# A change to a kernel

A Trainium2 kernel in raw Bass for eight cores. Each change is traced through the code before it is run; then its result is given, and at the end why.

## The inputs

From the reference program:

~~~python
kernel_name = 'mk_adj_preln_d4_adj_r2_cc2d4e'
~~~

The reference program's inputs, by name, type and shape, before any split over the cores:

~~~text
x: float32 [8, 1024, 128]
adj: float32 [8, 1024, 1024]
L0_gnn_eps: float32 [1]
L0_gnn_W1: float32 [128, 256]
L0_gnn_b1: float32 [256]
L0_gnn_W2: float32 [256, 128]
L0_gnn_b2: float32 [128]
L1_gnn_W: float32 [128, 128]
L1_gnn_b: float32 [128]
L2_gnn_W_q: float32 [128, 128]
L2_gnn_W_k: float32 [128, 128]
L2_gnn_W_v: float32 [128, 128]
L2_gnn_W_e: float32 [8, 1]
L2_gnn_W_o: float32 [128, 128]
L3_gnn_W: float32 [4, 128, 128]
L3_gnn_w1: float32 [4, 128]
L3_gnn_b1: float32 [4]
L3_gnn_w2: float32 [4, 128]
L3_gnn_b2: float32 [4]
L3_gnn_alpha: float32 [4]
L3_gnn_bias: float32 [4, 128]
~~~

## The kernel

This version passes the check below. Parts that the changes do not touch are left out, as marked.

~~~python
from contextlib import ExitStack
import numpy as np
import concourse.bass as bass
from concourse import mybir
F32 = mybir.dt.float32
BF16 = mybir.dt.bfloat16
I32 = mybir.dt.int32
ALU = mybir.AluOpType
ACT = mybir.ActivationFunctionType
AX = mybir.AxisListType
P = 128
MASKED = -1.0e30
PENALTY = 1.0e9
LN_EPS = 1e-5
TINY = 1e-20
LEAK = 0.2
def graph_layers(nc, x_in, adj_rows, adj_cols, early_in, late_in, w3_rows_in, out, scratch, shifts, rho_row, sizes):
    _, T, D = x_in.shape
    N = T * P
    C1, H, H3 = sizes["hidden"] // P, sizes["heads"], sizes["gat_heads"]
    HD = D // H
    HALF = 512
    NH = N // HALF
    PARTS = 3
    KS = 6 * HD
    RING = 8
    SCALE = float(HD) ** -0.5
    HT = T // 2
    LN_ACT = T - 2
    WARM = (10, 14, 20, 14, 4, 18, 3)
    assert D == P and NH == 2 and H == 8 and T == 8 and H3 == 4
    uses, count = {}, [0] * 4
    def use(unit, *key):
        uses[key] = (unit, count[unit])
        count[unit] += 1
    use(0, "agg", 0)
# ... lines 37 to 50 left out
    DIRECT = 2
    MAX_UNITS = [2, 1] + [[2, 1, 0, 3][n % 4] for n in range(H * T - 2)]
    def max_order(h):
        return [0, 2, 3, 4, 1, 5, 6, 7] if h else list(range(T))
    for h in range(H):
        for i, t in enumerate(max_order(h)):
# ... lines 57 to 63 left out
    FOLDS = 6
    fold_order = []
    for h in range(H):
        fold_order += [(h - 1, 1), (h - 1, 2), (h, 0), (h - 1, 3), (h - 1, 4), (h - 1, 5)] if h else [(h, 0)]
    fold_order += [(H - 1, step) for step in range(1, FOLDS)]
    use(2, "pv", 0)
    use(3, "pv", 1)
    BLOCKS = [(j, g) for j in range(T) for g in range(2)]
    HG = H // 2
    for j, g in BLOCKS:
        for h in range(HG * g, HG * g + HG):
            use(h % 2, "score", j, h)
    for k in range(NH):
        use(k, "oN", k)
    for k in range(NH):
        use(2 + k, "oT", k)
    for k in range(NH):
        use(k, "wo", k)
    use(2, "hT", 3)
# ... lines 83 to 93 left out
    VW = P + 1
    ACC_W = VW + 1
    ACC_PARTS = [(0, 1, 2), (3, 4, 5), (6, 7)]
    with ExitStack() as ctx:
        def sb(name, shape, dt=F32):
            return ctx.enter_context(nc.sbuf_tensor(name, shape, dt))
        def sem(name):
            return ctx.enter_context(nc.semaphore(name))
        U = [ctx.enter_context(nc.psum_tensor(f"U{i}", [P, N], F32)) for i in range(4)]
        fields = {}
        def pack(tensor, widths):
            at = 0
            for name, width in widths.items():
                fields[name] = tensor[:, at:at + width]
                at += width
            assert at == tensor.shape[1]
# ... lines 110 to 121 left out
        identE = sb("identE", [P, P])
        takeB = identE[:, :].bitcast(BF16).rearrange("p (s n) -> p s n", s=2)
        u12 = sb("u12", [P, 2, H3])
        col = sb("col", [P, 64])
# ... lines 126 to 145 left out
        V_END = T * H3 * VW
# ... lines 147 to 154 left out
        misc = sb("misc", [P, 3 * N])
        parts = misc[:, :].bitcast(BF16).rearrange("p (s k n) -> p s k n", s=2, k=PARTS)
        va = sb("va", [P, T, H, 32])
        xin = sb("xin", [P, T, P])
# ... lines 159 to 166 left out
        RD = len(rd)
# ... lines 168 to 187 left out
        setup_dve = sem("setup_dve")
        u12_ready = sem("u12_ready")
        w3a_ready = sem("w3a_ready")
        rows_in = [sem(f"rows_in{i}") for i in range(T)]
        cols_in = [sem(f"cols_in{i}") for i in range(T)]
        adj_max = sem("adj_max")
        adj_sum = sem("adj_sum")
        plain_sum = sem("plain_sum")
        mask_ready = sem("mask_ready")
        x_based = sem("x_based")
        x_stored = sem("x_stored")
        out_ready = sem("out_ready")
        full = [sem(f"full{i}") for i in range(4)]
        free = [sem(f"free{i}") for i in range(4)]
        own_dve = sem("own_dve")
        passed = sem("passed")
        mneg_ready = sem("mneg_ready")
        ln_var = sem("ln_var")
        ln_rstd = sem("ln_rstd")
        ln_coef = sem("ln_coef")
        h_ready = sem("h_ready")
        h_rest = sem("h_rest")
        deg_ok = sem("deg_ok")
        deg_power = sem("deg_power")
        taken_out = sem("taken_out")
        q_part = sem("q_part")
        k_first = sem("k_first")
        k_part = sem("k_part")
        parts_out = sem("parts_out")
        k_head = sem("k_head")
        stacked = sem("stacked")
        folded = sem("folded")
        shift_out = sem("shift_out")
        shift_in = [sem(f"shift_in{c}") for c in range(2)]
        half_out = sem("half_out")
        ones_row = sem("ones_row")
        m0_ready = sem("m0_ready")
        pm_ready = sem("pm_ready")
        pm_used = sem("pm_used")
        weights = sem("weights")
        pv_half = sem("pv_half")
        tile_used = sem("tile_used")
        f2_part = sem("f2_part")
        rho_small = sem("rho_small")
        rho_clipped = sem("rho_clipped")
        rho_out = sem("rho_out")
        rho_in = [sem(f"rho_in{h}") for h in range(H3)]
        decays = sem("decays")
        d_ready = sem("d_ready")
        k_ready = sem("k_ready")
        hb_ready = sem("hb_ready")
        rd_ready = sem("rd_ready")
        mixed = sem("mixed")
# ... lines 241 to 246 left out
        def wait_full(eng, *key):
            u, n = uses[key]
            eng.wait_ge(full[u], n + 1)
            return U[u]
        def wait_free(*key):
            u, n = uses[key]
            nc.tensor.wait_ge(free[u], n + 1)
            return U[u]
        def wait_read(eng, *key):
            u, n = uses[key]
            eng.wait_ge(free[u], n + 2)
        def wait_fold(eng, h, step):
            eng.wait_ge(folded, fold_order.index((h, step)) + 1)
        def apart(eng):
            eng.sem_inc(passed, 1)
        def wait_normalised(eng, i, t):
            if t < LN_ACT:
                eng.wait_ge(h_ready, i * LN_ACT + t + 1)
            else:
                eng.wait_ge(h_rest, i + 1)
        def freed(ins, *key):
            return ins.then_inc(free[uses[key][0]], 1)
        def filled(ins, *key):
            return ins.then_inc(full[uses[key][0]], 1)
        E0 = T * H
        W0 = T * H + T
        def sums_of(h, part):
            u, at = (U[h % 2], (part[0] // 3) * HALF) if part[0] < 6 else (U[2], (h % 2) * HALF)
            return u[:, at:at + len(part) * ACC_W].rearrange("p (t c) -> p t c", c=ACC_W)[:, :, P]
        def acc_of(h, t):
            if t < 6:
                at = (t // 3) * HALF + (t % 3) * ACC_W
                return U[h % 2][:, at:at + VW]
            at = (h % 2) * HALF + (t - 6) * ACC_W
            return U[2][:, at:at + VW]
        @block.sync
        def _(sp):
            for k in range(2):
                c = slice(k * HT, (k + 1) * HT)
                sp.dma_start(xin[:, c, :], x_in[:, c, :]).then_inc(x_loaded[k], 16)
            sp.dma_start(early[:, :], early_in).then_inc(early_loaded, 16)
            for t in range(T):
                sp.dma_start(adjT[:, t, :], adj_cols[t]).then_inc(cols_in[t], 16)
            for t in range(T):
                sp.dma_start(adjN[:, t, :], adj_rows[t]).then_inc(rows_in[t], 16)
            sp.dma_start(late[:, :], late_in).then_inc(late_loaded, 16)
            sp.dma_start(ring[:, 2, :], w3_rows_in).then_inc(w3v_loaded, 16)
            for s in range(2):
                if s == 0:
                    sp.wait_ge(q_part, PARTS)
                else:
                    sp.wait_ge(k_first, 1)
                    sp.wait_ge(k_part, PARTS - 1)
                sp.dma_start(scratch[s].rearrange("k r n -> r k n"), parts[:, s, :, :]).then_inc(parts_out, 16)
            sp.wait_ge(parts_out, 32)
            for s, dst in ((0, qs), (1, ks)):
                src = scratch[s].rearrange("k (h d) n -> k d h n", h=H)
                order = (0, 0, 0, 1, 1, 2) if s == 0 else (0, 1, 2, 0, 1, 0)
                for i, k in enumerate(order):
                    sp.dma_start(dst[i * HD:(i + 1) * HD, :, :], src[k]).then_inc(stacked, 16)
            for c in range(2):
                wait_read(sp, "maxT", c)
                sp.dma_start(shifts[c * 4 * N:(c + 1) * 4 * N].rearrange("(k p) -> k p", p=P), mrow[:, c, :]).then_inc(shift_out, 16)
                sp.wait_ge(shift_out, 16 * c + 16)
                sp.dma_start(qs[KS:KS + 1, 4 * c:4 * c + 4, :].rearrange("a h n -> a (h n)"),
                             shifts[c * 4 * N:(c + 1) * 4 * N].unsqueeze(0)).then_inc(shift_in[c], 16)
            wait_read(sp, "rho")
            sp.dma_start(rho_row.rearrange("(k p) -> k p", p=P), rho_rows).then_inc(rho_out, 16)
            sp.wait_ge(rho_out, 16)
            for h in range(H3):
                sp.dma_start(rho[h], rho_row[h * N:(h + 1) * N].unsqueeze(0).to_broadcast([P, N])).then_inc(rho_in[h], 16)
            for k, part in enumerate(ACC_PARTS):
                c = slice(part[0], part[-1] + 1)
                sp.wait_ge(out_ready, k + 1)
                sp.dma_start(out[:, c, :], elu_total.rearrange("p (t d) -> p t d", t=T)[:, c, :]).then_inc(x_stored, 16)
            sp.wait_ge(x_stored, len(ACC_PARTS) * 16)
        @block.gpsimd
        def _(pool):
            nc.gpsimd.memset(ident[:, :], 0.0).then_inc(setup_pool, 1)
            nc.gpsimd.memset(one, 1.0).then_inc(setup_pool, 1)
            nc.gpsimd.memset(mhalf, -0.5).then_inc(setup_pool, 1)
            nc.gpsimd.memset(minus_one, -1.0).then_inc(setup_pool, 1)
            pool.wait_ge(setup_pool, 4)
            nc.gpsimd.affine_select(out=ident[:, :], in_=ident[:, :], compare_op=ALU.not_equal, fill=1.0,
                                    base=0, pattern=[[-1, P]], channel_multiplier=1).then_inc(setup_pool, 1)
            pool.wait_ge(setup_pool, 5)
            def norm(k, between=None):
                for half in range(2):
                    c = slice(half * HT, half * HT + HT)
                    pool.wait_ge(ln_var, 2 * k + half + 1)
                    nc.gpsimd.tensor_tensor(rstd[:, c], ve[:, c], mhalf[:, c], ALU.pow).then_inc(ln_rstd, 1)
                    if half == 0 and between:
                        between()
            def degree_power(k):
                c = slice(k * HT, (k + 1) * HT)
                pool.wait_ge(deg_ok, k + 1)
                nc.gpsimd.tensor_tensor(dpos[:, c], degc[:, c], mhalf[:, c], ALU.pow).then_inc(deg_power, 1)
            def penalised_bias(j):
                pool.wait_ge(cols_in[j], 16)
                if j:
                    pool.wait_ge(pm_ready, j)
                apart(pool)
                nc.gpsimd.tensor_scalar(m0[:, :], adjT[:, j, :], 0.0, MASKED, ALU.is_equal, ALU.mult).then_inc(m0_ready, 1)
                pool.wait_ge(m0_ready, j + 1)
                if j >= 2:
                    pool.wait_ge(pm_used, j - 1)
                s = (j % 2) * 2 * N
                nc.gpsimd.tensor_tensor(pm[:, s:s + N], m0[:, :], adjT[:, j, :], ALU.add)
                nc.gpsimd.tensor_tensor(pm[:, s + N:s + 2 * N], m0[:, :], adjT[:, j, :], ALU.subtract).then_inc(pm_ready, 1)
            norm(0)
            wait_normalised(pool, 0, LN_ACT - 1)
            wait_normalised(pool, 0, T - 1)
            nc.gpsimd.tensor_tensor(xin[:, :, :], xin[:, :, :], b2r.unsqueeze(1).to_broadcast([P, T, P]), ALU.add).then_inc(x_based, 1)
            penalised_bias(0)
            degree_power(0)
            norm(1, between=lambda: degree_power(1))
            penalised_bias(1)
            norm(2)
            for j in range(2, T):
                penalised_bias(j)
            wait_read(pool, "amax")
            pool.wait_ge(pm_ready, T)
            for j in range(T):
                nc.gpsimd.tensor_tensor(adjT[:, j, :], adjT[:, j, :], amT[:, :], ALU.subtract).then_inc(d_ready, 1)
            norm(3)
            pool.wait_ge(u12_ready, 1)
            wait_normalised(pool, 3, LN_ACT - 1)
            wait_normalised(pool, 3, T - 1)
            pool.wait_ge(pm_used, T)
            for t in range(T):
                nc.gpsimd.tensor_tensor(hb[:, t, :].rearrange("p (h d) -> p h d", h=H3), b3r,
                                        hN[:, t, :].unsqueeze(1).to_broadcast([P, H3, P]), ALU.add).then_inc(hb_ready, 1)
        @block.scalar
        def _(act):
            def normalise(k, src):
                for t in range(LN_ACT):
                    if t % HT == 0:
                        act.wait_ge(ln_coef, 2 * k + t // HT + 1)
                    nc.scalar.activation(hN[:, t, :], src[:, t, :], ACT.Relu, bias=nm[:, t:t + 1],
                                         scale=rstd[:, t:t + 1]).then_inc(h_ready, 1)
            def to_sbuf(dst, *key):
                u = wait_full(act, *key)
                freed(nc.scalar.activation(dst, u[:, :], ACT.Copy), *key)
            def to_sbuf_halves(dst, *key):
                u = wait_full(act, *key)
                nc.scalar.activation(dst[:, 0:HALF], u[:, 0:HALF], ACT.Copy).then_inc(half_out, 1)
                freed(nc.scalar.activation(dst[:, HALF:N], u[:, HALF:N], ACT.Copy), *key)
            def row_sum(t):
                act.wait_ge(rows_in[t], 16)
                nc.scalar.activation(dump, adjN[:, t, :], ACT.Copy, accum_out=asum[:, t:t + 1]).then_inc(plain_sum, 1)
                act.wait_ge(plain_sum, t + 1)
            def exp_sum(t):
                act.wait_ge(adj_max, t + 1)
                nc.scalar.activation(dump, adjN[:, t, :], ACT.Exp, bias=namax[:, t:t + 1],
                                     accum_out=esum[:, t:t + 1]).then_inc(adj_sum, 1)
                act.wait_ge(adj_sum, t + 1)
            def shift_row(c):
                u = wait_full(act, "maxT", c)
                freed(nc.scalar.activation(mrow[:, c, :], u[0:4 * T, 0:P], ACT.Copy), "maxT", c)
            normalise(0, xin)
            act.wait_ge(setup_pool, 5)
            nc.scalar.activation(ks[KS:KS + 1, :, :].rearrange("a h n -> a (h n)"), one[KS:KS + 1, :].to_broadcast([1, H * N]),
                                 ACT.Copy).then_inc(ones_row, 1)
            for t in range(3):
                row_sum(t)
            to_sbuf_halves(tmpT, "agg", 0)
            row_sum(3)
            act.wait_ge(early_loaded, 16)
            for c in range(C1):
                u = wait_full(act, "hid", c)
                freed(nc.scalar.activation(hid[:, c, :], u[:, :], ACT.Relu, bias=b1c[:, c:c + 1]), "hid", c)
            for t in range(HT, T):
                row_sum(t)
            to_sbuf(amT[:, :], "amax")
            normalise(1, x)
            for t in range(T):
                exp_sum(t)
            to_sbuf_halves(tmpT, "agg", 1)
            nc.scalar.activation(va[:, :, :, HD:32], one.unsqueeze(1).unsqueeze(1).to_broadcast([P, T, H, 32 - HD]), ACT.Copy)
            normalise(2, x)
            to_sbuf_halves(hT, "hT", 2)
            def q_bits(k):
                u = wait_full(act, "q", k)
                nc.scalar.activation(parts[:, 0, k, :], u[:, :], ACT.Copy, scale=SCALE).then_inc(q_part, 1)
                act.wait_ge(q_part, k + 1)
                act.sem_inc(free[uses[("q", k)][0]], 1)
            def k_bits(k):
                u = wait_full(act, "k", k)
                nc.scalar.activation(parts[:, 1, k, :], u[:, :], ACT.Copy).then_inc(k_part, 1)
                act.wait_ge(k_part, k)
                act.sem_inc(free[uses[("k", k)][0]], 1)
            q_bits(0)
            u = wait_full(act, "v")
            freed(nc.scalar.activation(va[:, :, :, 0:HD], u[:, :].rearrange("p (t h d) -> p t h d", t=T, h=H), ACT.Copy), "v")
            k_bits(1)
            q_bits(1)
            k_bits(2)
            q_bits(2)
            for h in range(H):
                if h >= 2:
                    wait_fold(act, h - 2, FOLDS - 1)
                for t in max_order(h):
                    if t >= DIRECT:
                        to_sbuf(folds[:, h % 2, t - DIRECT, :], "max", h, t)
                if h == 5:
                    shift_row(0)
            shift_row(1)
            for b, (j, g) in enumerate(BLOCKS):
                for h4 in range(HG):
                    n = b * HG + h4
                    wait_read(act, "score", j, HG * g + h4)
                    nc.scalar.activation(ring[:, n % RING, :], ring[:, n % RING, :], ACT.Exp).then_inc(weights, 1)
            for k in range(NH):
                u = wait_full(act, "pv", 1)
                c = slice(k * HALF, (k + 1) * HALF)
                ins = nc.scalar.activation(hT[:, c], u[:, c], ACT.Copy)
                if k == 0:
                    ins.then_inc(pv_half, 1)
                else:
                    freed(ins, "pv", 1)
            def exp_adj(j):
                act.wait_ge(d_ready, j + 1)
                act.wait_ge(tile_used, E0 + j - RING + 1)
                nc.scalar.activation(ring[:, j, :], adjT[:, j, :], ACT.Exp).then_inc(weights, 1)
            def penalty(j):
                act.wait_ge(weights, E0 + j + 1)
                nc.scalar.activation(adjT[:, j, :], adjT[:, j, :], ACT.Exp, scale=PENALTY).then_inc(k_ready, 1)
            exp_adj(0)
            for k in range(NH):
                u = wait_full(act, "oT", k)
                freed(nc.scalar.activation(hT[:, k * HALF:(k + 1) * HALF], u[:, 0:HALF], ACT.Copy), "oT", k)
            for j in range(1, 4):
                exp_adj(j)
            normalise(3, x)
            to_sbuf_halves(hT, "hT", 3)
            for j in range(4, T):
                exp_adj(j)
            nc.scalar.activation(vals[:, :, :, P], one.unsqueeze(1).to_broadcast([P, T, H3]), ACT.Copy).then_inc(ones_col, 1)
            wait_read(act, "f2b")
            nc.scalar.activation(td[:, :, :], f2m[:, :, :], ACT.Exp)
# ... lines 487 to 489 left out
            u = wait_full(act, "rho")
            freed(nc.scalar.activation(rho_rows, u[0:H3 * T, 0:P], ACT.Copy), "rho")
            for j in range(1, T):
                penalty(j)
            def scaled_rho(h, j):
                n = h * T + j
                if n >= RD:
                    act.wait_ge(mixed, n - RD + 1)
                else:
                    act.wait_ge(decays, 1)
                if j == 0:
                    act.wait_ge(rho_in[h], 16)
                nc.scalar.activation(rd[n % RD], rho[h], ACT.Copy, scale=dj[:, j, h:h + 1]).then_inc(rd_ready, 1)
            def elu_exp(h):
                act.wait_ge(val_ready, h + 1)
                if h:
                    act.wait_ge(elu_done, h)
                nc.scalar.activation(expo, val, ACT.Exp, bias=minus_one).then_inc(exp_ready, 1)
            for h in range(H3):
                for j in range(T):
# ... lines 510 to 512 left out
                    if h == 0 and j == 3:
                        act.wait_ge(tile_used, W0)
                        freed(nc.scalar.activation(caT[:, :], U[2][:, :], ACT.Copy), "ca")
            h = H3 - 1
            elu_exp(h - 1)
# ... lines 518 to 523 left out
        def _(pe):
            for i in range(4):
                pe.sem_inc(free[i], 1)
            pe.wait_ge(setup_pool, 5)
            def half(ap, i):
                return ap[:, i * HALF:(i + 1) * HALF]
            def halves(u, lhsT, rhs, second=None):
                for i in range(NH):
                    if i and second:
                        second()
                    last = pe.matmul(half(u, i), lhsT, half(rhs, i), start=True, stop=True)
                return last
            def made(*key):
                wait_read(pe, *key)
            def half_made(i):
                pe.wait_ge(half_out, i + 1)
            def aggregate(i, diag):
                u = wait_free("agg", i)
                for m in range(T):
                    if i == 0:
                        pe.wait_ge(cols_in[m], 16)
                    wait_normalised(pe, i, m)
                    for k in range(NH):
                        pe.matmul(half(u, k), hN[:, m, :], half(adjT[:, m, :], k), start=(m == 0), stop=False, skip_group_check=True)
                    last = pe.matmul(u[:, m * P:(m + 1) * P], hN[:, m, :], diag, start=False, stop=(m == T - 1), skip_group_check=True)
                filled(last, "agg", i)
            def features_up(k, *key):
                u = wait_free(*key)
                for t in range(T):
                    if t == HT:
                        keep_clock(WARM[4])
                    wait_normalised(pe, k, t)
                    last = pe.transpose(u[:, t * P:(t + 1) * P], hN[:, t, :], ident[:, :])
                filled(last, *key)
            def keep_clock(count):
                for _ in range(count):
                    pe.matmul(U[3][:, 0:P], ident[:, :], ident[:, :], start=True, stop=True)
            keep_clock(WARM[0])
            pe.wait_ge(setup_dve, 1)
# ... lines 563 to 565 left out
            for c in range(C1):
                u = wait_free("hid", c)
                filled(halves(u, w1[:, c * P:(c + 1) * P], tmpT, None if c else lambda: made("agg", 0)), "hid", c)
            for k in range(2):
                for c in range(C1):
                    made("hid", c)
                    if c == 0:
                        u = wait_free("mlp", k)
                    for t in range(HT):
                        n = k * HT + t
                        last = pe.matmul(u[:, t * P:(t + 1) * P], hid[:, c, n * P:(n + 1) * P], w2[:, c, :],
                                         start=(c == 0 and t == 0), stop=(c == C1 - 1), skip_group_check=True)
                filled(last, "mlp", k)
            u = wait_free("amax")
            pe.wait_ge(adj_max, T)
            for t in range(T):
                last = pe.transpose(u[:, t * P:(t + 1) * P], amax[:, t:t + 1].to_broadcast([P, P]), ident[:, :])
            filled(last, "amax")
            keep_clock(WARM[1])
            aggregate(1, ident[:, :])
            pe.wait_ge(late_loaded, 16)
            half_made(1)
            for k in range(2):
                u = wait_free("lin1", k)
                if k:
                    made("agg", 1)
                for t in range(HT):
                    n = k * HT + t
                    last = pe.matmul(u[:, t * P:(t + 1) * P], tmpT[:, n * P:(n + 1) * P], wT[:, 0, :], start=True, stop=True)
                filled(last, "lin1", k)
            keep_clock(WARM[2])
            features_up(2, "hT", 2)
            half_made(2)
            u = wait_free("k", 0)
            filled(halves(u, wT[:, 2, :], hT, lambda: made("hT", 2)), "k", 0)
            u = wait_free("q", 0)
            filled(halves(u, wT[:, 1, :], hT), "q", 0)
            u = wait_free("v")
            for t in range(T):
                last = pe.matmul(u[:, t * P:(t + 1) * P], hT[:, t * P:(t + 1) * P], wT[:, 3, :], start=True, stop=True)
            filled(last, "v")
            def turn_shifts(c):
                u = wait_free("maxT", c)
                pe.wait_ge(mneg_ready, c + 1)
                apart(pe)
                filled(pe.transpose(u[0:4 * T, 0:P], mneg[:, 4 * c:4 * c + 4, :].rearrange("p h t -> p (h t)"), ident[:, :]), "maxT", c)
            def take_out(s, k):
                u = wait_free("qk"[s], k)
                for i in range(NH):
                    last = pe.matmul(half(u, i), takeB[:, s, :], half(parts[:, s, k - 1, :], i), start=False, stop=True, skip_group_check=True)
                filled(last, "qk"[s], k)
            pe.wait_ge(taken_out, 2)
            take_out(1, 1)
            take_out(0, 1)
            for h in range(H):
                pe.wait_ge(k_head, h + 1)
                for n, t in enumerate(max_order(h)):
                    if (h, n) == (0, 2):
                        take_out(1, 2)
                        take_out(0, 2)
                    u = wait_free("max", h, t)
                    for i in range(NH):
                        last = pe.matmul(half(u, i), parts[:, 0, 0, t * P:(t + 1) * P], half(kh[h], i), start=True, stop=t < DIRECT)
                    if t >= DIRECT:
                        if h == 0:
                            pe.wait_ge(mask_ready, t + 1)
                        for i in range(NH):
                            last = pe.matmul(half(u, i), identB[:, :], half(maskN[t], i), start=False, stop=True)
                    filled(last, "max", h, t)
                if h == 5:
                    turn_shifts(0)
            def attend(b, k):
                j, g = BLOCKS[b]
                pv = U[uses["pv", g][0]]
                if k == 0:
                    pe.wait_ge(weights, (b + 1) * HG)
                for h4 in range(HG):
                    last = pe.matmul(pv[32 * h4:32 * h4 + 32, k * HALF:(k + 1) * HALF], va[:, j, HG * g + h4, :],
                                     half(ring[:, (b * HG + h4) % RING, :], k),
                                     start=(j == 0), stop=(j == T - 1), tile_position=(0, 32 * h4), skip_group_check=True)
                if k == 1:
                    last.then_inc(tile_used, HG)
            pe.wait_ge(stacked, 192)
            pe.wait_ge(ones_row, 1)
            made("v")
            wait_free("pv", 0)
            for b, (j, g) in enumerate(BLOCKS):
                if j == 0:
                    pe.wait_ge(shift_in[g], 16)
                for h4 in range(HG):
                    h = HG * g + h4
                    u = wait_free("score", j, h)
                    filled(halves(u, ks[0:KS + 1, h, j * P:(j + 1) * P], qs[0:KS + 1, h, :]), "score", j, h)
                    if (b, h4) == (0, 1):
                        wait_free("maxT", 1)
# ... lines 661 to 668 left out
            pe.wait_ge(tile_used, T * H - HG)
            pe.sem_inc(full[uses["pv", 0][0]], 1)
            attend(len(BLOCKS) - 1, 0)
            attend(len(BLOCKS) - 1, 1)
            pe.wait_ge(tile_used, T * H)
            pe.sem_inc(full[uses["pv", 1][0]], 1)
            for k in range(NH):
                u = wait_free("oN", k)
                for g, src in ((0, tmpT), (1, hT)):
                    if k == 0 and g == 1:
                        pe.wait_ge(pv_half, 1)
                    else:
                        made("pv", g)
                    for t in range(HT):
                        n = k * HT + t
                        last = pe.transpose(u[:, g * HALF + t * P:g * HALF + (t + 1) * P], src[:, n * P:(n + 1) * P], ident[:, :])
                filled(last, "oN", k)
            for k in range(NH):
                u = wait_free("oT", k)
                made("oN", k)
                for t in range(HT):
                    last = pe.transpose(u[:, t * P:(t + 1) * P], hN[:, k * HT + t, :], ident[:, :])
                filled(last, "oT", k)
            for k in range(NH):
                u = wait_free("wo", k)
                made("oT", k)
                for t in range(HT):
                    n = k * HT + t
                    last = pe.matmul(u[:, t * P:(t + 1) * P], hT[:, n * P:(n + 1) * P], wT[:, 4, :], start=True, stop=True)
                filled(last, "wo", k)
            keep_clock(WARM[3])
            features_up(3, "hT", 3)
            half_made(3)
            def softmax_adj(j):
                u = wait_free("ca") if j == 0 else U[uses[("ca",)][0]]
                pe.wait_ge(weights, E0 + j + 1)
                for k in range(NH):
                    last = pe.matmul(half(u, k), hN[:, j, :], half(ring[:, j, :], k), start=(j == 0), stop=(j == T - 1),
                                     skip_group_check=True)
                last.then_inc(tile_used, 1)
            def features(t):
                u = wait_free("fts", t)
                filled(pe.matmul(u[:, 0:H3 * P], hT[:, t * P:(t + 1) * P], fields["w3"], start=True, stop=True), "fts", t)
            u = wait_free("f12")
            pe.wait_ge(u12_ready, 1)
            for t in range(T):
                if t == HT:
                    made("hT", 3)
                last = pe.matmul(u[:, t * 2 * H3:(t + 1) * 2 * H3], hT[:, t * P:(t + 1) * P], u12[:, :, :].rearrange("p k h -> p (k h)"),
                                 start=True, stop=True)
            filled(last, "f12")
            features(0)
            u = wait_free("f2t")
            pe.wait_ge(f2_part, 1)
            filled(pe.transpose(u[0:H3, 0:P], f2p, ident[:, :]), "f2t")
            features(1)
            u = wait_free("f2b")
            filled(pe.matmul(u[:, 0:H3], f2top.to_broadcast([H3, P]), ident[0:H3, 0:H3], start=True, stop=True), "f2b")
            for t in range(2, 4):
                softmax_adj(t - 2)
                features(t)
            u = wait_free("rho")
            pe.wait_ge(rho_clipped, 1)
            filled(pe.transpose(u[0:H3 * T, 0:P], rhoN[:, :, :].rearrange("p h t -> p (h t)"), ident[:, :]), "rho")
            for t in range(4, T):
                features(t)
# ... lines 735 to 737 left out
            def base(c):
                u = wait_free("base", c)
                made("ca")
                pe.wait_ge(w3a_ready, 1)
                for i in range(2):
                    t = 2 * c + i
                    last = pe.matmul(half(u, i), caT[:, t * P:(t + 1) * P], w3a, start=True, stop=True)
                filled(last, "base", c)
            def weigh(h, j, t):
                return pe.matmul(acc_of(h, t), ring[:, j, t * P:(t + 1) * P], vals[:, j, h, :],
                                 start=(j == 0 and t in (0, 3, 6)), stop=(j == T - 1), skip_group_check=True)
            LAST_J = 5
            pe.wait_ge(ones_col, 1)
            for h in range(H3):
                wait_free("acc", h)
                for j in range(LAST_J if h == H3 - 1 else T):
                    pe.wait_ge(mixed, h * T + j + 1)
                    for t in range(T):
                        if j == 0 and t == 6:
                            if h < 2:
                                made("ca")
                            else:
                                pe.wait_ge(val_ready, h - 1)
                        last = weigh(h, j, t)
# ... lines 762 to 771 left out
        def _(dve):
            V = nc.vector
            steps = [0]
            def own(ins):
                steps[0] += 1
                ins.then_inc(own_dve, 1)
                dve.wait_ge(own_dve, steps[0])
            def own_freed(ins, *key):
                freed(ins, *key)
                wait_read(dve, *key)
            def layer_norm(i, src, ready=None, with_degree=False):
                def coefficients(k):
                    c = slice(k * HT, k * HT + HT)
                    dve.wait_ge(ln_rstd, 2 * i + k + 1)
                    if with_degree:
                        dve.wait_ge(deg_power, k + 1)
                        own(V.tensor_tensor(dinv[:, c], deg[:, c], dpos[:, c], ALU.mult))
                        own(V.tensor_tensor(rstd[:, c], rstd[:, c], dinv[:, c], ALU.mult))
                    V.scalar_tensor_tensor(nm[:, c], mv[:, c, 0], -1.0, rstd[:, c], ALU.mult, ALU.mult).then_inc(ln_coef, 1)
                for k in range(2):
                    if ready:
                        ready(k)
                    if k:
                        coefficients(k - 1)
                    for t in range(k * HT, k * HT + HT):
                        last = V.bn_stats(st[:, t, :], src[:, t, :])
                    own(last)
                    apart(dve)
                    for t in range(k * HT, k * HT + HT):
                        last = V.bn_aggr(mv[:, t, :], st[:, t, :])
                    own(last)
                    c = slice(k * HT, k * HT + HT)
                    V.tensor_scalar(ve[:, c], mv[:, c, 1], LN_EPS, None, ALU.add).then_inc(ln_var, 1)
                coefficients(1)
                dve.wait_ge(ln_coef, 2 * i + 2)
                for t in range(LN_ACT, T):
                    ins = V.tensor_scalar(hN[:, t, :], src[:, t, :], rstd[:, t:t + 1], nm[:, t:t + 1], ALU.mult, ALU.add)
                own(ins)
                V.tensor_scalar(hN[:, LN_ACT:T, :], hN[:, LN_ACT:T, :], 0.0, None, ALU.max).then_inc(h_rest, 1)
            def half_nodes(u):
                return u[:, 0:HALF].rearrange("p (t d) -> p t d", t=HT)
            def set_diagonal(k):
                dve.wait_ge(x_loaded[k], 16)
                if k:
                    dve.wait_ge(early_loaded, 16)
                    dve.wait_ge(setup_pool, 5)
                    own(V.tensor_scalar(oneE, epsc, 1.0, None, ALU.add))
                    V.tensor_scalar(identE[:, :], ident[:, :], oneE, None, ALU.mult).then_inc(setup_dve, 1)
# ... lines 820 to 822 left out
            def degrees(k):
                c = slice(k * HT, (k + 1) * HT)
                dve.wait_ge(plain_sum, (k + 1) * HT)
                own(V.tensor_scalar(deg[:, c], asum[:, c], 1.0, None, ALU.add))
                V.tensor_scalar(degc[:, c], deg[:, c], 1e-30, None, ALU.max).then_inc(deg_ok, 1)
                own(V.tensor_scalar(deg[:, c], deg[:, c], 0.0, None, ALU.is_gt))
# ... lines 829 to 834 left out
            def add_mlp(k):
                u = wait_full(dve, "mlp", k)
                c = slice(k * HT, (k + 1) * HT)
                own_freed(V.tensor_tensor(x[:, c, :], xin[:, c, :], half_nodes(u), ALU.add), "mlp", k)
                if k:
                    degrees(1)
            dve.wait_ge(x_based, 1)
            layer_norm(1, x, ready=add_mlp, with_degree=True)
            V.tensor_scalar(takeB[:, 0, :], ident[:, :], -1.0 / SCALE, None, ALU.mult).then_inc(taken_out, 1)
            V.tensor_scalar(takeB[:, 1, :], ident[:, :], -1.0, None, ALU.mult).then_inc(taken_out, 1)
            dve.wait_ge(late_loaded, 16)
            dve.wait_ge(w3v_loaded, 16)
# ... lines 847 to 850 left out
            own(V.tensor_scalar(signf[:, :], wec, 0.0, float(N), ALU.is_lt, ALU.mult))
            own(V.tensor_copy(signi[:, :], signf[:, :]))
            own(V.tensor_scalar(oma, alc, -1.0, 1.0, ALU.mult, ALU.add))
            for i in range(2):
                own(V.tensor_tensor(utmp[:, :, :], w3, w3v[:, i, :, :], ALU.mult))
                own(V.tensor_reduce(u12[:, i, :], utmp[:, :, :], AX.X, ALU.add))
            own(V.tensor_scalar(fields["b3"], fields["b3"], 1.0, None, ALU.add))
            dve.sem_inc(u12_ready, 1)
            sign = [dve.value_load(signi[0:1, h:h + 1], min_val=0, max_val=N) for h in range(H // 2)]
            for t in range(T):
                dve.wait_ge(adj_sum, max(t, 1))
                if t:
                    dve.wait_ge(mask_ready, t)
                V.tensor_scalar(maskN[t], adjN[:, t, :], 0.0, MASKED, ALU.is_equal, ALU.mult).then_inc(mask_ready, 1)
            dve.wait_ge(adj_sum, T)
            V.reciprocal(re, esum)
            def add_lin1(k):
                c = slice(k * HT, (k + 1) * HT)
                u = wait_full(dve, "lin1", k)
                for t in range(HT):
                    n = k * HT + t
                    ins = V.scalar_tensor_tensor(hN[:, n, :], u[:, t * P:(t + 1) * P], dinv[:, n:n + 1], bgr, ALU.mult, ALU.add)
                own_freed(ins, "lin1", k)
                own(V.scalar_tensor_tensor(x[:, c, :], hN[:, c, :], 0.0, x[:, c, :], ALU.max, ALU.add))
            layer_norm(2, x, ready=add_lin1)
            sign += [dve.value_load(signi[0:1, h:h + 1], min_val=0, max_val=N) for h in range(H // 2, H)]
            u = wait_full(dve, "k", 0)
            V.tensor_copy(parts[:, 1, 0, :], u[:, :]).then_inc(k_first, 1)
            dve.wait_ge(k_first, 1)
            dve.sem_inc(free[uses[("k", 0)][0]], 1)
            def head_keys(*heads):
                for h in heads:
                    V.tensor_scalar(kh[h], parts[:, 1, 0, :], headm[:, h:h + 1], None, ALU.mult).then_inc(k_head, 1)
            head_keys(0, 1, 2)
            def fold(h, step):
                width = HALF >> max(step - 1, 0)
                if step < 2:
                    wait_read(dve, "max", h, DIRECT + 3 * step + 2)
                    f = folds[:, h % 2, 3 * step:3 * step + 3, :]
                else:
                    wait_fold(dve, h, step - 1)
                    f = folds[:, h % 2, 0:T - DIRECT, :]
                if step == FOLDS - 1:
                    ins = V.tensor_reduce(mx[:, h, DIRECT:T], f[:, :, 0:2 * width], AX.X, ALU.max)
                else:
                    ins = V.tensor_tensor(f[:, :, 0:width], f[:, :, 0:width], f[:, :, width:2 * width], ALU.max)
                ins.then_inc(folded, 1)
            def direct_max(h, t):
                u = wait_full(dve, "max", h, t)
                apart(dve)
                freed(V.tensor_tensor_reduce(u[:, :], u[:, :], maskN[t], 1.0, 3.0 * MASKED, ALU.add, ALU.max,
                                             mx[:, h, t:t + 1]), "max", h, t)
            def shifts_of(c):
                wait_fold(dve, 4 * c + 3, FOLDS - 1)
                wait_read(dve, "max", 4 * c + 3, DIRECT - 1)
                g = slice(4 * c, 4 * c + 4)
                own(V.tensor_tensor(mneg[:, g, :], wpos[:, g].unsqueeze(2).to_broadcast([P, 4, T]),
                                    amax.unsqueeze(1).to_broadcast([P, 4, T]), ALU.mult))
                own(V.tensor_tensor(mneg[:, g, :], mneg[:, g, :], mx[:, g, :], ALU.add))
                V.tensor_scalar(mneg[:, g, :], mneg[:, g, :], -1.0, None, ALU.mult).then_inc(mneg_ready, 1)
            for h in range(H):
                direct_max(h, 0)
                if h:
                    fold(h - 1, 1)
                    fold(h - 1, 2)
                else:
                    head_keys(3, 4, 5)
                direct_max(h, 1)
                if h == 0:
                    head_keys(6, 7)
                fold(h, 0)
                if h:
                    fold(h - 1, 3)
                    fold(h - 1, 4)
                    fold(h - 1, 5)
                if h == 4:
                    shifts_of(0)
            for step in range(1, FOLDS):
                fold(H - 1, step)
            shifts_of(1)
            def pm_done(j):
                wait_read(dve, "score", j, H - 2)
                wait_read(dve, "score", j, H - 1)
                dve.sem_inc(pm_used, 1)
            for b, (j, g) in enumerate(BLOCKS):
                dve.wait_ge(pm_ready, j + 1)
                for h in range(HG * g, HG * g + HG):
                    n = b * HG + h % HG
                    u = wait_full(dve, "score", j, h)
                    if n >= RING:
                        dve.wait_ge(tile_used, n - RING + 1)
                    ins = V.scalar_tensor_tensor(ring[:, n % RING, :], pm[:, bass.ds(sign[h] + (j % 2) * 2 * N, N)],
                                                 wabs[:, h:h + 1], u[:, :], ALU.mult, ALU.add)
                    freed(ins, "score", j, h)
                    if b and h % HG == 1 and BLOCKS[b - 1][1]:
                        pm_done(BLOCKS[b - 1][0])
# ... lines 947 to 949 left out
            V.tensor_tensor(w3a.rearrange("p (h n) -> p h n", h=H3), w3, oma.unsqueeze(2).to_broadcast([P, H3, P]), ALU.mult).then_inc(w3a_ready, 1)
            for k in range(NH):
                u = wait_full(dve, "oN", k)
                o4 = u[:, :].rearrange("p (g t h d) -> p g t h d", g=2, t=HT, h=4)
# ... lines 954 to 958 left out
            def add_wo(k):
                u = wait_full(dve, "wo", k)
                c = slice(k * HT, (k + 1) * HT)
                own_freed(V.tensor_tensor(x[:, c, :], x[:, c, :], half_nodes(u), ALU.add), "wo", k)
            layer_norm(3, x, ready=add_wo)
            def features(t):
                u = wait_full(dve, "fts", t)
                freed(V.tensor_copy(vals[:, t, :, 0:P], u[:, 0:H3 * P].rearrange("p (h d) -> p h d", h=H3)), "fts", t)
# ... lines 967 to 985 left out
            def base(c):
                u = wait_full(dve, "base", c)
                dve.wait_ge(hb_ready, 2 * c + 2)
                for i in range(2):
                    t = 2 * c + i
                    ins = V.scalar_tensor_tensor(hb[:, t, :], u[:, i * HALF:(i + 1) * HALF], re[:, t:t + 1], hb[:, t, :], ALU.mult, ALU.add)
                freed(ins, "base", c)
            x_of = x[:, :, :].rearrange("p t d -> p (t d)")
            def normalise_part(h, part):
                t0, n = part[0], len(part)
                own(V.reciprocal(r1[:, h, t0:t0 + n], sums_of(h, part)))
                own(V.tensor_scalar(r1[:, h, t0:t0 + n], r1[:, h, t0:t0 + n], alc[:, h:h + 1], None, ALU.mult))
                for t in part:
                    ins = V.scalar_tensor_tensor(val[:, t * P:(t + 1) * P], acc_of(h, t)[:, 0:P], r1[:, h, t:t + 1],
                                                 hb[:, t, h * P:(h + 1) * P], ALU.mult, ALU.add)
                return ins
            def elu(h):
                dve.wait_ge(exp_ready, h + 1)
                own(V.scalar_tensor_tensor(expo, expo, 1.0, val, ALU.min, ALU.max))
                V.scalar_tensor_tensor(x_of, expo, 1.0 / H3, x_of, ALU.mult, ALU.add).then_inc(elu_done, 1)
# ... lines 1006 to 1033 left out
def kernel(**inputs):
# ... lines 1035 to 1041 left out
    def by_rows(w):
        return w.reshape(-1, P, w.shape[-1]).transpose(1, 0, 2).reshape(P, -1)
    def same(v):
        return _np.broadcast_to(v.reshape(1, -1), (P, v.size))
# ... lines 1046 to 1059 left out
    for g in range(graphs):
        per_graph.append({
# ... lines 1062 to 1064 left out
            **shared})
    nc = _bacc.Bacc("TRN2", target_bir_lowering=False, num_devices=1)
    given = {name: nc.dram_tensor(name, v.shape, _mybir.dt.from_np(v.dtype), kind="ExternalInput").ap() for name, v in per_graph[0].items()}
    out = nc.dram_tensor("out_x", (P, tiles, width), _mybir.dt.float32, kind="ExternalOutput").ap()
    scratch = nc.dram_tensor("scratch_qk_parts", (2, 3, width, nodes), _mybir.dt.bfloat16, kind="Internal").ap()
    shifts = nc.dram_tensor("scratch_shifts", (sizes["heads"] * nodes,), _mybir.dt.bfloat16, kind="Internal").ap()
    rho_row = nc.dram_tensor("scratch_rho", (sizes["gat_heads"] * nodes,), _mybir.dt.float32, kind="Internal").ap()
# ... lines 1072 to 1076 left out
~~~

## The check

Each version is built for the chip and then run in the instruction-level simulator with its race detector on. The run must end, and the outputs must be finite and agree with the reference within bounds. A version can fail by a data race, a semaphore race, a deadlock, NaN or inf, wrong values, a read of memory that it has not written, or a refusal by the build. The simulator fills memory that was never written with NaN and refuses most reads of bytes that still belong to an earlier tile.

## Change 1, to the kernel above

~~~diff
--- before.py
+++ after.py
@@ -211,7 +211,6 @@
         deg_power = sem("deg_power")
         taken_out = sem("taken_out")
         q_part = sem("q_part")
-        k_first = sem("k_first")
         k_part = sem("k_part")
         parts_out = sem("parts_out")
         k_head = sem("k_head")
@@ -292,11 +291,7 @@
             sp.dma_start(late[:, :], late_in).then_inc(late_loaded, 16)
             sp.dma_start(ring[:, 2, :], w3_rows_in).then_inc(w3v_loaded, 16)
             for s in range(2):
-                if s == 0:
-                    sp.wait_ge(q_part, PARTS)
-                else:
-                    sp.wait_ge(k_first, 1)
-                    sp.wait_ge(k_part, PARTS - 1)
+                sp.wait_ge((k_part, q_part)[s == 0], PARTS)
                 sp.dma_start(scratch[s].rearrange("k r n -> r k n"), parts[:, s, :, :]).then_inc(parts_out, 16)
             sp.wait_ge(parts_out, 32)
             for s, dst in ((0, qs), (1, ks)):
@@ -357,11 +352,12 @@
             wait_normalised(pool, 0, LN_ACT - 1)
             wait_normalised(pool, 0, T - 1)
             nc.gpsimd.tensor_tensor(xin[:, :, :], xin[:, :, :], b2r.unsqueeze(1).to_broadcast([P, T, P]), ALU.add).then_inc(x_based, 1)
-            penalised_bias(0)
+            for j in range(2):
+                penalised_bias(j)
             degree_power(0)
             norm(1, between=lambda: degree_power(1))
-            penalised_bias(1)
             norm(2)
+            pool.wait_ge(mneg_ready, 2)
             for j in range(2, T):
                 penalised_bias(j)
             wait_read(pool, "amax")
@@ -430,22 +426,16 @@
                 nc.scalar.activation(parts[:, 0, k, :], u[:, :], ACT.Copy, scale=SCALE).then_inc(q_part, 1)
                 act.wait_ge(q_part, k + 1)
                 act.sem_inc(free[uses[("q", k)][0]], 1)
-            def k_bits(k):
-                u = wait_full(act, "k", k)
-                nc.scalar.activation(parts[:, 1, k, :], u[:, :], ACT.Copy).then_inc(k_part, 1)
-                act.wait_ge(k_part, k)
-                act.sem_inc(free[uses[("k", k)][0]], 1)
             q_bits(0)
             u = wait_full(act, "v")
             freed(nc.scalar.activation(va[:, :, :, 0:HD], u[:, :].rearrange("p (t h d) -> p t h d", t=T, h=H), ACT.Copy), "v")
-            k_bits(1)
             q_bits(1)
-            k_bits(2)
-            q_bits(2)
             for h in range(H):
                 if h >= 2:
                     wait_fold(act, h - 2, FOLDS - 1)
                 for t in max_order(h):
+                    if (h, t) == (0, DIRECT + 1):
+                        q_bits(2)
                     if t >= DIRECT:
                         to_sbuf(folds[:, h % 2, t - DIRECT, :], "max", h, t)
                 if h == 5:
@@ -596,10 +586,17 @@
             keep_clock(WARM[2])
             features_up(2, "hT", 2)
             half_made(2)
+            def take_out(s, k):
+                u = wait_free("qk"[s], k)
+                for i in range(NH):
+                    last = pe.matmul(half(u, i), takeB[:, s, :], half(parts[:, s, k - 1, :], i), start=False, stop=True, skip_group_check=True)
+                filled(last, "qk"[s], k)
             u = wait_free("k", 0)
             filled(halves(u, wT[:, 2, :], hT, lambda: made("hT", 2)), "k", 0)
             u = wait_free("q", 0)
             filled(halves(u, wT[:, 1, :], hT), "q", 0)
+            pe.wait_ge(taken_out, 2)
+            take_out(1, 1)
             u = wait_free("v")
             for t in range(T):
                 last = pe.matmul(u[:, t * P:(t + 1) * P], hT[:, t * P:(t + 1) * P], wT[:, 3, :], start=True, stop=True)
@@ -609,19 +606,13 @@
                 pe.wait_ge(mneg_ready, c + 1)
                 apart(pe)
                 filled(pe.transpose(u[0:4 * T, 0:P], mneg[:, 4 * c:4 * c + 4, :].rearrange("p h t -> p (h t)"), ident[:, :]), "maxT", c)
-            def take_out(s, k):
-                u = wait_free("qk"[s], k)
-                for i in range(NH):
-                    last = pe.matmul(half(u, i), takeB[:, s, :], half(parts[:, s, k - 1, :], i), start=False, stop=True, skip_group_check=True)
-                filled(last, "qk"[s], k)
-            pe.wait_ge(taken_out, 2)
-            take_out(1, 1)
-            take_out(0, 1)
             for h in range(H):
                 pe.wait_ge(k_head, h + 1)
                 for n, t in enumerate(max_order(h)):
-                    if (h, n) == (0, 2):
+                    if (h, n) == (0, 1):
                         take_out(1, 2)
+                        take_out(0, 1)
+                    if (h, n) == (0, 3):
                         take_out(0, 2)
                     u = wait_free("max", h, t)
                     for i in range(NH):
@@ -874,14 +865,18 @@
                 own(V.scalar_tensor_tensor(x[:, c, :], hN[:, c, :], 0.0, x[:, c, :], ALU.max, ALU.add))
             layer_norm(2, x, ready=add_lin1)
             sign += [dve.value_load(signi[0:1, h:h + 1], min_val=0, max_val=N) for h in range(H // 2, H)]
-            u = wait_full(dve, "k", 0)
-            V.tensor_copy(parts[:, 1, 0, :], u[:, :]).then_inc(k_first, 1)
-            dve.wait_ge(k_first, 1)
-            dve.sem_inc(free[uses[("k", 0)][0]], 1)
+            def k_bits(k):
+                u = wait_full(dve, "k", k)
+                V.tensor_copy(parts[:, 1, k, :], u[:, :]).then_inc(k_part, 1)
+                dve.wait_ge(k_part, k + 1)
+                dve.sem_inc(free[uses[("k", k)][0]], 1)
+            k_bits(0)
             def head_keys(*heads):
                 for h in heads:
                     V.tensor_scalar(kh[h], parts[:, 1, 0, :], headm[:, h:h + 1], None, ALU.mult).then_inc(k_head, 1)
-            head_keys(0, 1, 2)
+            head_keys(0)
+            k_bits(1)
+            head_keys(1, 2)
             def fold(h, step):
                 width = HALF >> max(step - 1, 0)
                 if step < 2:
@@ -914,10 +909,10 @@
                     fold(h - 1, 1)
                     fold(h - 1, 2)
                 else:
-                    head_keys(3, 4, 5)
+                    k_bits(2)
                 direct_max(h, 1)
                 if h == 0:
-                    head_keys(6, 7)
+                    head_keys(*range(3, H))
                 fold(h, 0)
                 if h:
                     fold(h - 1, 3)
~~~

### Trace

1. The diff, hunk by hunk.
 - The semaphore `k_first` is removed.
 - SP: the stores of `parts[:, s]` wait on `q_part` (s=0) or `k_part` (s=1), each for 3.
 - Pool: `penalised_bias(1)` moves ahead of `degree_power(0)`, touching `m0`, `pm[2N:4N]`, `cols_in[1]`, `pm_ready`. A wait `mneg_ready >= 2` is put before j=2..7.
 - ACT: `k_bits` is removed. `q_bits(2)` moves between the evacuations of max(0,2) and max(0,3).
 - PE: `take_out` is defined earlier. `take_out(1,1)` goes before `v`, `take_out(1,2)` and `take_out(0,1)` to (0,1), `take_out(0,2)` to (0,3).
 - DVE: `k_bits(0..2)` writes `parts[:, 1, k]`. The `head_keys` groups become 0; 1,2; 3..7.

2. Units. `MAX_UNITS` begins 2, 1, 2, 1, 0, 3. The q and k chains accumulate with `start=False` and span max(0,0) and max(0,1) in the old order. The Trainium skill's PSUM page says a first matmul clears the written-bits of its whole bank, so a chain in unit 1 or 2 would have lost its partial there. That leaves units 0 and 3 for k and q. The lines that register them are left out. The new last pieces come at n=1 (k) and n=3 (q), and units 0 and 3 are first taken by max at n=4 and n=5. `v` likewise cannot share the chains' banks, since it lay between pieces 0 and 1 of both.

3. Counts. `uses` is built before the streams and is unchanged. Does the new issue order agree with it? On each chain's unit the order stays 0, 1, 2 and then a max tile. Only the interleaving between different units changed, and counts are per unit. The waits `free[u] >= n + 1` therefore still name the right release.

4. The k chain by hand.
 - PE issues k0. DVE `k_bits(0)` waits full, copies to `parts[:, 1, 0]`, takes `k_part` to 1, waits `k_part >= k + 1` = 1 and increments `free`.
 - PE waits `taken_out >= 2`, which DVE reached before `layer_norm(2)`. `take_out(1,1)` waits the release, reads `parts[:, 1, 0]` and fills k1.
 - DVE does `head_keys(0)`, then `k_bits(1)`: `k_part` 2, release.
 - PE issues `v`, max(0,0), then at n=1 `take_out(1,2)`, which waits that release and reads `parts[:, 1, 1]`.
 - DVE runs `head_keys(1, 2)`, `direct_max(0,0)`, then `k_bits(2)`: `k_part` 3, release.
 
 Each `parts` slice is written, and its completion awaited, before the release that lets PE read it or overwrite the bank.

5. The q chain by hand.
 - ACT: `q_bits(0)`, `v`, `q_bits(1)`. The last needs `take_out(0,1)`, issued at PE n=1. PE gets there after `k_head >= 1`, max(0,0), and the release of k by `k_bits(1)`. None of those waits for ACT beyond `v` and `q_bits(0)`.
 - ACT then evacuates max(0,2), and at t=3 runs `q_bits(2)`. PE issues max(0,2) at n=2, and at n=3 `take_out(0,2)` after the release by `q_bits(1)`.
 - Max(0,3) follows on PE, and ACT evacuates it after `q_bits(2)`.
 
 The test is (h, t) on ACT against (h, n) on PE, but `max_order(0)` is `list(range(T))`, so n equals t at head 0.

6. Is there a cycle over DVE?
 - `direct_max(0,0)` needs max(0,0) only.
 - `k_bits(2)` needs PE n=1's first action, which needs only `k_bits(1)`, earlier on DVE.
 - `direct_max(0,1)` needs `take_out(0,1)` (release by `q_bits(0)`) and max(0,1).
 - Max(0,2) reuses unit 2 after `direct_max(0,0)`; max(0,3) reuses unit 1 after `direct_max(0,1)`.
 - `fold(0,0)` waits for max(0,4) to be read. That tile needs the release of unit 0 by `k_bits(2)` or `q_bits(2)`, both earlier in their queues.
 - PE at h=3 needs `k_head >= 4`, from `head_keys(*range(3, H))` ahead of `fold(0,0)`.
 
 Every wait points backwards, so the streams advance.

7. The `head_keys` read `parts[:, 1, 0]`. DVE program order alone would not make this safe, as the skill's VectorE page warns about read-after-write on that engine. `dve.wait_ge(k_part, k + 1)` with k=0 supplies the wait. All eight heads are produced once: 1 + 2 + 5.

8. SP. Old: three ACT `q_part` steps, and for k one DVE step plus two ACT steps. New: `(k_part, q_part)[s == 0]` yields `q_part` for s=0 and `k_part` for s=1, each reaching exactly 3. `k_part` has one producer, DVE, whose copies are each awaited before the next, so value 3 means all three slices landed. No printed line still names `k_first`; `PARTS` is 3.
 Could the stacked loads into `qs` and `ks` now land earlier than some other reader of those bytes allows? They follow `parts_out >= 32`, hence `q_part` 3, which now comes after PE's max(0,2) and ACT's evacuation of it. The point is later in PE order than before.

9. New writer for `parts[:, 1, 1:3]`. Which earlier ACT or PE accesses of `misc` could lose their order? The lines placing other views are partly left out. DVE has by then passed `adj_sum >= T`, both `lin1` waits and the k0 wait, which put ACT's sums and PE's earlier matmuls behind it. As operands, the copies go from fp32 PSUM to bf16 SBUF on VectorE, one PSUM input, the form already used for slice 0. Values match too: ACT `Copy` carried no scale for k, and `takeB[:, 1]` is plainly -1.

10. Pool, early part. `penalised_bias(1)` waits `cols_in[1] >= 16`, `pm_ready >= 1`, then `m0_ready >= 2`. No `pm_used` wait applies at j=1. It reads `adjT[:, 1]`, which only Pool's later subtract and ACT's penalty overwrite. Its waits depend on DMA and Pool alone, so `degree_power(0)` is delayed but not blocked. `m0` bytes were already written at this place for j=0.
 The new fact is that `pm[2N:4N]` is now written before `ln_var >= 4`. Formerly the end of the MLP preceded it through `norm(1)`. The lines that place `pm` and `hid` are left out. Pool's `pm_used >= T` wait before `hb` suggests `pm` shares bytes with `hb`, but `hb` is a late user. No printed line gives `hid` or the early weights the same bytes.

11. Pool, late part. `mneg_ready` is incremented by `shifts_of(0)` and `shifts_of(1)`, total 2. Does DVE need Pool before the second? It needs `norm(2)`, which stands ahead of the wait. After `shifts_of(1)` DVE enters the blocks, where j=0 and j=1 need `pm_ready` 1 and 2, both already given. For j=2 Pool writes `m0`, then waits `pm_used >= 1`, given by `pm_done(0)` during the j=1 blocks, before DVE requires `pm_ready >= 3`. The added wait only delays writes that previously could extend into the score phase anyway.

12. Same-bank contacts. During DVE's copy of k, PE may write q or `v`, and ACT may read q or `v`; these are different units, hence different banks. Writes into the k banks wait for the release sent after the copy completes. That closes collisions.

13. Weighing. The semaphores, the accumulation chains and the queue orders all close on printed lines. The riskiest new access is the early write of `pm[2N:4N]`, whose possible sharing with MLP data sits in left-out lines; the printed lines show no clash, as `pm_ready` and `m0_ready` order it within Pool. The riskiest access that a line does close is PE's read of `parts[:, 1, k - 1]`, closed by `dve.wait_ge(k_part, k + 1)` before the release. The forecast is a pass, with a data race on `pm` as the remaining risk.

Verdict before the run: it passes the check (chance of passing: 77 in 100).

### Result

The version failed with a data race.

~~~text
RaceCondition: Single-core race (core 0)
READ(misc) without proper synchronization with prior op WRITE(misc) which is Activation instruction #46, but this READ is only synchronized with Activation instructions through #45.
Prior Instruction I-324 : ACT Activation wait:S[full3]>=1 out=[dt.bfloat16@misc_set:[[6144, 128], [1, 1024]]] in=[dt.float32@U3_set:[[1024, 128], [1, 1024]], 0, 0.25, 0] func=ActivationFunctionType.Copy  update:S[q_part]++1
Current Instruction I-946 :  PE Matmult wait:S[free2]>=3 out=[dt.float32@U2_set:[[1024, 128], [1, 512]]] in=[dt.bfloat16@adjN_set+1024:[[16384, 128], [1, 512]], dt.bfloat16@misc_set:[[6144, 128], [1, 128]]] start_tensor_calc=True stop_tensor_calc=True tile_size=(128, 128) tile_position=(0, 0) 
~~~

## Trying a fix

The message names ACT's I-324 as the writer: scale 0.25, from U3 into `misc` at offset 0, incrementing `q_part`. That is `q_bits(0)` writing `parts[:, 0, 0]`. The reader is PE's I-946, into U2 after `free2` >= 3: max(0,0), whose stationary operand is `parts[:, 0, 0, t * P:(t + 1) * P]`. In the old order `take_out(0,1)` stood before the head loop and waited for the release that `q_bits(0)` gives after `q_part >= 1`. The change moved it to (0,1), behind max(0,0). What remains, `k_head >= 1` and the wait for unit 2, carries ACT only through instruction #45. Step 5 tracked that release only for the accumulation chain. A repair must give PE the first q slice before max(0,0). A direct wait on `q_part` does so and keeps the new order of pieces. The k slices are read only through `kh`, after `k_head`, or after their releases.

~~~diff
--- before.py
+++ after.py
@@ -607,4 +607,5 @@
                 apart(pe)
                 filled(pe.transpose(u[0:4 * T, 0:P], mneg[:, 4 * c:4 * c + 4, :].rearrange("p h t -> p (h t)"), ident[:, :]), "maxT", c)
+            pe.wait_ge(q_part, 1)
             for h in range(H):
                 pe.wait_ge(k_head, h + 1)
~~~

`q_part` 1 is the completion of the very write named, so every max matmul follows it. `q_bits(0)` needs only q0, issued before `v`, so no cycle arises. Counts 2 and 3 come after ACT has awaited count 1, so the wait for at least 1 is sound. The remaining risk is a second fault hidden behind this one, in the moved k copies or in the delayed Pool writes of `pm`, whose placement is left out. A pass is more likely than not. Chance of passing: 85 in 100.

The patched version passed the check.

The pass confirms that the wait closes the race; the patched version was not run on a chip. The patch cures the fault and gives up only max(0,0) starting ahead of `q_bits(0)`, which its operand forbids. "The k slices are read only through `kh`, after `k_head`, or after their releases" leaves out one reader: SP's store reads `parts[:, 1, :, :]` after `k_part` reaches 3. "What remains" also omits PE's waits on `taken_out`, inside `take_out(1,1)` and for `v`. No other printed place needs mending.

## Why change 1 failed

A read on one engine of what another engine wrote must follow a wait that implies the producer's completion; the overview page says that engines run in parallel and synchronize only through semaphores. Before the change, the wait inside `take_out(0, 1)`, ahead of the head loop, protected max(0,0): ACT gives that release only after `act.wait_ge(q_part, k + 1)`. `filled(..., "q", 0)` orders PE's product before ACT's copy, not the copy before PE's read. A chip could be harmed: the same page calls unsynchronized concurrent access a real hazard, and stale slice data could enter the maxima (not run).

The trace in hindsight. Step 5 stopped short: "None of those waits for ACT beyond `v` and `q_bits(0)`." As a cycle check this holds, but it never asks whether max(0,0) waits for `q_bits(0)` at all. Step 4 issues max(0,0) before `take_out(1,2)`, yet never names its operand `parts[:, 0, 0, ...]`; its closing line about each `parts` slice covers k only.

Step 13 therefore should not say that everything closes. Its remaining risk, `pm` written early, is not what the message reports, and the patched version passes with that order unchanged.

Step 2's conclusion holds, though the cleared bits are not the whole reason: the two `start=True` halves of max(0,0) or max(0,1) write all 512 columns of both banks, so a partial there would be overwritten at once. Step 6 shows only freedom from a cycle, which says nothing about races.

To carry over. When a matmul chain or other wait-bearing call moves past a later instruction, list every operand that instruction reads and find the wait that still orders each producer before it, here q slice 0 after `take_out(0, 1)` moved.
